# A change to a kernel

A Trainium2 kernel in Tile. Each change is traced through the code before it is run; then its result is given, and at the end why.

## The inputs

From the reference program:

~~~python
kernel_name = 'mk_seq_preln_d1_jaxref_r8_1b1e2f'
_drawn_inputs = setup_inputs
def setup_inputs(seed: int=0):
    np.random.seed(seed)
    _w = jnp.asarray
    def _L0_attn_setup():
        import jax, jax.numpy as jnp
        import numpy as np
        B, T, D = (2, 256, 128)
        H = 16
        HD = D // H
        key = jax.random.key(seed)
        ks = jax.random.split(key, 6)
        s = D ** (-0.5)
        x = jax.random.normal(ks[0], (B, T, D), dtype=jnp.float32)
        Wq = jax.random.normal(ks[1], (D, D), dtype=jnp.float32) * s
        Wk = jax.random.normal(ks[2], (D, D), dtype=jnp.float32) * s
        Wv = jax.random.normal(ks[3], (D, D), dtype=jnp.float32) * s
        Wo = jax.random.normal(ks[4], (D, D), dtype=jnp.float32) * s
        bo = jnp.zeros((D,), dtype=jnp.float32)
        return {'x': x, 'Wq': Wq, 'Wk': Wk, 'Wv': Wv, 'Wo': Wo, 'bo': bo}
    _L0_attn_in = _L0_attn_setup()
    def _L0_ffn_setup():
        import jax, jax.numpy as jnp
        import numpy as np
        TEMPERATURE = 1.0
        TOPK = 2
        key = jax.random.key(seed)
        ks = jax.random.split(key, 6)
        S, B, H, F, E = (256, 4, 128, 512, 8)
        x = jax.random.normal(ks[0], (S, B, H), dtype=jnp.float32)
        gate_w = jax.random.normal(ks[1], (E, H), dtype=jnp.float32) * (1.0 / np.sqrt(H))
        w1 = jax.random.normal(ks[2], (E, H, F), dtype=jnp.float32) * (1.0 / np.sqrt(H))
        b1 = jnp.zeros((E, F), dtype=jnp.float32)
        w2 = jax.random.normal(ks[3], (E, F, H), dtype=jnp.float32) * (1.0 / np.sqrt(F))
        b2 = jnp.zeros((E, H), dtype=jnp.float32)
        return {'x': x, 'gate_w': gate_w, 'w1': w1, 'b1': b1, 'w2': w2, 'b2': b2}
    _L0_ffn_in = _L0_ffn_setup()
    _d = {'L0_attn_x': _L0_attn_in['x'], 'L0_attn_Wq': _L0_attn_in['Wq'], 'L0_attn_Wk': _L0_attn_in['Wk'], 'L0_attn_Wv': _L0_attn_in['Wv'], 'L0_attn_Wo': _L0_attn_in['Wo'], 'L0_attn_bo': _L0_attn_in['bo'], 'L0_ffn_gate_w': _L0_ffn_in['gate_w'], 'L0_ffn_w1': _L0_ffn_in['w1'], 'L0_ffn_b1': _L0_ffn_in['b1'], 'L0_ffn_w2': _L0_ffn_in['w2'], 'L0_ffn_b2': _L0_ffn_in['b2']}
    _x0 = _d['L0_attn_x']
    _d['L0_attn_x'] = jax.random.normal(jax.random.fold_in(jax.random.key(seed), 1), (8, 512, 128), dtype=_x0.dtype)
    del _x0
    return _d
def setup_inputs(seed=0):
    import zlib
    import numpy as np
    out = dict(_drawn_inputs(seed))
    spreads = {'L0_attn_bo': (0.0, 0.1), 'L0_ffn_b1': (0.0, 0.274), 'L0_ffn_b2': (0.0, 0.1)}
    factors = {}
    for name, (base, spread) in spreads.items():
        noise = np.random.default_rng([zlib.crc32(name.encode()), seed]).standard_normal(out[name].shape)
        drawn = base * np.exp(spread * noise) if base else spread * noise
        out[name] = jnp.asarray(drawn.astype(out[name].dtype))
    for name, factor in factors.items():
        out[name] = (out[name] * factor).astype(out[name].dtype)
    return out
~~~

## The kernel

This version passes the check below. Parts that the changes do not touch are left out, as marked.

~~~python
from contextlib import ExitStack
import concourse.bass as bass
import concourse.tile as tile
from concourse import mybir
from concourse.bass import ts
from concourse.masks import make_identity
from concourse._compat import with_exitstack
F32 = mybir.dt.float32
I32 = mybir.dt.int32
BF16 = mybir.dt.bfloat16
AF = mybir.ActivationFunctionType
ALU = mybir.AluOpType
AX = mybir.AxisListType
PSUM = bass.MemoryType.PSUM
DRAM = bass.MemoryType.DRAM
P = 128
EPS = 1e-5
NEG = -1e30
BIG, SMALL = 2.0 ** 24, 2.0 ** -27
@with_exitstack
def preln_attn_moe(ctx: ExitStack, tc: tile.TileContext, x, wq, wk, wv, wo, bo,
                   gate_w, w1, b1, w2, b2, out):
    nc = tc.nc
    V = nc.vector
    B, T, D = x.shape
    E, _, F = w1.shape
    H, HD = 16, 8
    NT = T // P
    G, HG = 4, 4
    NP = H // 2
    FC = F // P
    SCALE = HD ** -0.5
    KS = 72
    KO = KS + 2
    LEVELS = ((96, 1, 4), (KO, 4, 4), (KO + 8, 16, 4), (KO + 10, 64, 2))
    LEAD = 0.55
    WARM = (40, 75, 4)
    XB = 3
    S_UNITS = (
# ... lines 40 to 43 left out
    T_UNITS = (
# ... lines 45 to 48 left out
    GROUPS = ((0, 1, 2, 3, 4, 5, 6), (7,))
    def tiles_of(n):
        return (2 * n * T + E * (P - 1)) // P
    def sure_tiles(n):
        return -(-(2 * n * T - E * (P - 1)) // P)
    STEPS = []
# ... lines 55 to 57 left out
        given = sum(m for j, _, m, _ in STEPS if j == k)
        STEPS.append((k, b, tiles_of(n) - given if last else sure_tiles(n) // 4 * 4 - given, last))
    MAXT = max(m for _, _, m, _ in STEPS)
    WROW = F + FC + D
    XROW = D + 2
    NTOK = max(len(g) for g in GROUPS) * T
    ROOM = (len(GROUPS[0]) * T + P, T)
    SPARE = E - 1
    const = ctx.enter_context(tc.tile_pool(name="const", bufs=1))
    work = ctx.enter_context(tc.tile_pool(name="work", bufs=2))
    small = ctx.enter_context(tc.tile_pool(name="small", bufs=2))
    dram = ctx.enter_context(tc.tile_pool(name="dram", bufs=2, space=DRAM))
    slots = ctx.enter_context(tc.tile_pool(name="slots", bufs=1, space=DRAM))
    ps_sc = ctx.enter_context(tc.tile_pool(name="ps_sc", bufs=4, space=PSUM))
    ps_mm = ctx.enter_context(tc.tile_pool(name="ps_mm", bufs=3, space=PSUM))
    ps_o = ctx.enter_context(tc.tile_pool(name="ps_o", bufs=1, space=PSUM))
    idle_bf = const.tile([P, 2 * P], BF16, tag="idlebf", name="idle_bf")
    V.memset(idle_bf, 0.0)
    def keep_warm(n, name):
        idle = ps_mm.tile([P, T], F32, tag="mm", name=f"idle_{name}")
        for _ in range(n):
            nc.tensor.matmul(
                idle[:, : 2 * P], lhsT=idle_bf[:, :P], rhs=idle_bf, start=True, stop=True
            )
    def load_x(b):
        t = const.tile([P, NT, D], F32, tag=f"x{b}", name=f"x_{b}")
        nc.sync.dma_start(out=t, in_=x[b].rearrange("(c p) d -> p c d", p=P))
        return t
    xt = {0: load_x(0)}
    def load_w(w, name):
        t = const.tile([P, D], F32, tag=name, name=name)
        nc.sync.dma_start(out=t, in_=w)
        return t
    wq_sb, wk_sb = load_w(wq, "wq_sb"), load_w(wk, "wk_sb")
    wv_sb, wo_sb = load_w(wv, "wv_sb"), load_w(wo, "wo_sb")
    bo_sb = const.tile([P, D], F32, tag="bo", name="bo_sb")
    nc.sync.dma_start(out=bo_sb, in_=bo.partition_broadcast(P))
    xt[1] = load_x(1)
    ident = const.tile([P, P], F32, tag="ident", name="ident")
    make_identity(nc, ident)
    ident_bf = const.tile([P, P], BF16, tag="identbf", name="ident_bf")
    nc.vector.tensor_copy(ident_bf, ident)
    mhalf = const.tile([P, NT], F32, tag="mhalf", name="mhalf")
    nc.gpsimd.memset(mhalf, -0.5)
    ones = const.tile([P, E], F32, tag="ones", name="ones")
    nc.vector.memset(ones, 1.0)
    rev = const.tile([P, NT, E], F32, tag="rev", name="rev")
    VC = HD + 1
    q2_buf, k2_buf, va_buf, pm_buf = [], [], [], []
    ones_bf = const.tile([P, P], BF16, tag="onesbf", name="ones_bf")
    nc.gpsimd.memset(ones_bf, 1.0)
    step = BIG / SMALL
    feature = []
    for s in range(2):
        f = const.tile([P, P], BF16, tag=f"feature{s}", name=f"feature_{s}")
        nc.gpsimd.memset(f, 0.0)
        feature.append(f)
    for k in range(2):
        nc.gpsimd.affine_select(
            out=feature[1], in_=feature[1], pattern=[[0, P]], compare_op=ALU.not_equal,
            fill=1.0, base=-(KS + k), channel_multiplier=1,
        )
    for row, size, radix in LEVELS:
        for digit in range(radix):
            of_k = 1.0 / step * step ** (digit - 1)
            of_q = -(BIG * step if digit == 0 else SMALL * step ** (2 - digit))
            for s, value in ((0, of_q), (1, of_k)):
                if digit == (radix - 1, 0)[s]:
                    continue
                f = feature[s].rearrange("p (n i) -> p n i", i=size)
                nc.gpsimd.affine_select(
                    out=f, in_=f, pattern=[[1, P // size], [0, size]],
                    compare_op=ALU.not_equal, fill=value, base=radix * row - digit,
                    channel_multiplier=-radix,
                )
    empty = const.tile([P, XROW], F32, tag="empty", name="empty")
    nc.gpsimd.memset(empty[:, :D], 0.0)
    nc.gpsimd.memset(empty[:, D : D + 1], -1.0)
    nc.gpsimd.memset(empty[:, D + 1 :], float(NTOK))
    def packed_buffers(k):
        q2 = const.tile([P, H, T], BF16, tag=f"q2{k}", name=f"q2{k}")
        k2 = const.tile([P, H, T], BF16, tag=f"k2{k}", name=f"k2{k}")
        for g in range(G):
            for s, t in enumerate((q2, k2)):
                (nc.vector if s == 0 else nc.gpsimd).tensor_copy(
                    t[64:, ts(g, HG)].rearrange("p h (t i) -> p (h t) i", i=P),
                    feature[s][64:].unsqueeze(1).to_broadcast([P - 64, HG * NT, P]),
                )
        q2_buf.append(q2)
        k2_buf.append(k2)
        va = const.tile([P, NT, H, VC], F32, tag=f"va{k}", name=f"va{k}")
        nc.gpsimd.memset(va[:, :, :, HD:], 1.0)
        va_buf.append(va)
        pm = const.tile([P, HG, 4, 4], F32, tag=f"pm{k}", name=f"pm{k}")
        nc.gpsimd.memset(pm, NEG)
        pm_buf.append(pm)
    packed_buffers(0)
    def mm_tile(name):
        return ps_mm.tile([P, T], F32, tag="mm", name=name)
    lower_bf = const.tile([P, P], BF16, tag="lowerbf", name="lower_bf")
    number = const.tile([P, MAXT, E], F32, tag="number", name="number")
    place_no = const.tile([P, MAXT], F32, tag="placeno", name="place_no")
    room = [const.tile([P, E + 1], F32, tag=f"room{k}", name=f"room{k}") for k in range(2)]
    token = const.tile([P, NT], F32, tag="token", name="token")
    gwT = const.tile([P, E], F32, tag="gwT", name="gwT")
    b1T = const.tile([P, E, FC], F32, tag="b1T", name="b1T")
    wrows = slots.tile([E, P, WROW], F32, tag="wrows", name="wrows")
    w2_sb = const.tile([P, FC * E * D], F32, tag="w2", name="w2_sb")
    xs, ys = [], []
    for k in range(2):
        n = E * ROOM[k] + SPARE * P
        xs.append(slots.tile([n, XROW], F32, tag=f"xs{k}", name=f"xs{k}"))
        ys.append(slots.tile([2 * NTOK + MAXT * P, D], F32, tag=f"ys{k}", name=f"ys{k}"))
    def setup():
# ... lines 172 to 195 left out
        gw_raw = const.tile([E, D], F32, tag="gwraw", name="gw_raw")
        nc.sync.dma_start(out=gw_raw, in_=gate_w)
        b1_raw = const.tile([E * FC, P], F32, tag="b1raw", name="b1_raw")
        nc.sync.dma_start(out=b1_raw, in_=b1.rearrange("e (c f) -> (e c) f", f=P))
        yield 0.4
        for dst, src, n in ((gwT, gw_raw, E), (b1T, b1_raw, E * FC)):
            pt = mm_tile(f"setup_{dst.name}")
            nc.tensor.transpose(pt[:, :n], src, ident[:n, :n])
            nc.vector.tensor_copy(
                dst if n == E else dst.rearrange("p e c -> p (e c)"), pt[:, :n]
            )
        pieces, after = [], []
# ... lines 208 to 215 left out
        for k, c0 in ((0, E * ROOM[0] // P), (1, 0)):
# ... lines 217 to 223 left out
        for n, (dst, src) in enumerate(pieces[:2] + after + pieces[2:]):
            yield 0.6 + 0.055 * n
            nc.sync.dma_start(out=dst, in_=src)
    def layernorm_T(src, name, t, each):
        stats = small.tile([P, NT, 6], F32, tag="stats", name=f"stats_{name}")
        mv = small.tile([P, NT, 2], F32, tag="mv", name=f"mv_{name}")
        for c in range(NT):
            nc.vector.bn_stats(stats[:, c, :], src[:, c, :])
            nc.vector.bn_aggr(mv[:, c, :], stats[:, c, :])
            yield t[0] + each * (c + 1)
        rstd = small.tile([P, NT], F32, tag="rstd", name=f"rstd_{name}")
        ve = small.tile([P, NT], F32, tag="ve", name=f"ve_{name}")
        nc.vector.tensor_scalar(ve, mv[:, :, 1], EPS, None, ALU.add)
        nc.gpsimd.tensor_tensor(rstd, ve, mhalf, ALU.pow)
        yield t[1]
        xn = work.tile(
            [P, NT, D if name[0] == "a" else XROW], F32, tag=f"xn{name[0]}", name=f"xn_{name}",
            bufs=1 if name[0] == "a" else XB,
        )
        for c in range(NT):
            nc.vector.tensor_scalar(
                xn[:, c, :D], src[:, c, :], mv[:, c, 0:1], rstd[:, c : c + 1],
                ALU.subtract, ALU.mult,
            )
            if c < NT - 1:
                yield t[1] + each * (c + 1)
        yield t[2]
        pt = mm_tile(f"xnTp_{name}")
        for c in range(NT):
            nc.tensor.transpose(pt[:, ts(c, P)], xn[:, c, :D], ident)
        xnT = work.tile([P, T], F32, tag=f"xnT{name[0]}", name=f"xnT_{name}", bufs=1)
        nc.scalar.copy(xnT, pt)
        return xn, xnT
    packed, shifted, attended, added = set(), set(), set(), set()
    def project():
        arranged = {}
        def arrange(k, groups):
            for s, w in enumerate((wq_sb, wk_sb)):
                t = const.tile([P, D], F32, tag=f"w{k}{s}", name=f"w_{k}_{s}")
                nc.scalar.copy(
                    t.rearrange("k (g d h) -> k g d h", g=groups, d=HD),
                    w.rearrange("k (g h d) -> k g d h", g=groups, d=HD),
                )
                arranged[k, s] = t
        arrange(0, G)
        keep_warm(WARM[0], "rows")
        for b in range(B):
# ... lines 271 to 278 left out
            pool, n = (slots, G) if b == 0 else (dram, 1)
            q_parts = pool.tile([n, 5, HD, H // n, T], BF16, tag=f"qparts{n}", name=f"qparts_{b}")
            k_parts = pool.tile([n, 3, HD, H // n, T], BF16, tag=f"kparts{n}", name=f"kparts_{b}")
# ... lines 282 to 284 left out
            def dense(s):
                pq[s] = mm_tile(f"pq_{b}_{s}")
                w = arranged[min(b, 1), s]
                nc.tensor.matmul(pq[s], lhsT=w, rhs=xnT, start=True, stop=True)
                part[s] = work.tile([P, 3, T], BF16, tag="part", name=f"part_{b}_{s}")
                nc.scalar.copy(part[s][:, 0, :], pq[s])
            def first_rest(s):
                rest[s] = work.tile([P, T], F32, tag="rest", name=f"rest_{b}_{s}")
                nc.vector.tensor_tensor(rest[s], pq[s], part[s][:, 0, :], ALU.subtract)
            def last_parts(s):
                nc.scalar.copy(part[s][:, 1, :], rest[s])
                (nc.vector if b == 0 else nc.gpsimd).tensor_tensor(
                    part[s][:, 2, :], rest[s], part[s][:, 1, :], ALU.subtract
                )
            queue = (nc.sync, nc.scalar if b == 0 else nc.sync)
            def to_dram(s, g):
                dst = (q_parts, k_parts)[s]
                rows = P // dst.shape[0]
                for m, at in ((3, 0), (2, 3))[: 2 - s]:
                    queue[s].dma_start(
                        out=dst[g, at : at + m].rearrange("c d h t -> (d h) c t"),
                        in_=part[s][ts(g, rows), 0:m, :],
                    )
            def pack(s, g):
                src = (q_parts, k_parts)[s]
                heads = H // src.shape[0]
                for r in range(3):
                    o = r if s == 0 else 0
                    place = (q2_buf, k2_buf)[s][b % 2][24 * r : 24 * r + 24, ts(g, heads)]
                    nc.sync.dma_start(
                        out=place,
                        in_=src[g, o : o + 3].rearrange("c d h t -> (c d) h t"),
                    )
# ... lines 318 to 330 left out
            else:
# ... lines 332 to 334 left out
                for g in range(G):
                    if g + 1 < G:
                        to_dram(0, g + 1)
                    for s in range(2):
                        pack(s, g)
                yield b - 1.18
            nc.gpsimd.tensor_tensor(
                xt[b], xt[b], bo_sb.unsqueeze(1).to_broadcast([P, NT, D]), ALU.add
            )
            assert b < 2 or (b - 2, G - 1, 2) in shifted
            yield b - 0.99
            assert b < 2 or (b - 2, G - 1) in attended
            if b > 0:
                pack(0, 0)
                pack(1, 0)
            if b > 1:
                nc.sync.dma_start(
                    out=q2_buf[b % 2][KS:KO].rearrange("p h (t i) -> p (h t) i", i=2 * P),
                    in_=idle_bf[:2].unsqueeze(1).to_broadcast([2, H * 2, 2 * P]),
                )
            packed.add(b)
# ... lines 356 to 367 left out
            if b == 0:
                keep_warm(WARM[1], "packed")
    def shifts():
        late = []
        def transposed(b, g, nh):
            pt = mm_tile(f"nmTp_{b}_{g}").bitcast(BF16)
            nc.tensor.transpose(
                pt[:32, :P], nh.rearrange("p l n u t -> p (l n u t)"), ident_bf
            )
            nmT = small.tile([32, P], BF16, tag="nmT", name=f"nmT_{b}_{g}")
            nc.scalar.copy(nmT, pt[:32, :P])
            late.append(lambda: rows(b, g, nmT))
        def rows(b, g, nmT):
            for l in range(2):
                (nc.scalar if b == 0 else nc.sync).dma_start(
                    out=q2_buf[b % 2][KS + l : KS + l + 1, HG * g : HG * g + HG],
                    in_=nmT[16 * l : 16 * l + 16],
                )
            shifted.add((b, g, 2))
        for b in range(B):
            for g in range(G):
                t0 = b - LEAD + g / G + (0.1 if b == 0 < g else 0.0)
                yield t0
                assert b in packed
                q2, k2 = q2_buf[b % 2], k2_buf[b % 2]
                pm = pm_buf[g % 2].rearrange("p (u n) t k -> p u n (t k)", u=2)
                for pr in range(2):
                    n = 2 * g + pr
                    for i, unit in enumerate(S_UNITS):
                        yield t0 + (3 * pr + i) / 24
                        for v, bank in enumerate(unit):
                            ps = ps_sc.tile(
# ... lines 400 to 428 left out
                nm = small.tile([P, 2, 2, NT], F32, tag="nm", name=f"nm_{b}_{g}")
                for odd in range(2):
                    nc.vector.tensor_reduce(
                        nm.rearrange("p u n (a o) -> p (u n) a o", o=2)[:, :, :, odd],
                        pm_buf[g % 2].rearrange("p h (o a) k -> p h o a k", o=2)[:, :, odd],
                        AX.X, ALU.max, negate=True,
                    )
                nh = small.tile([P, 2, 2, 2, NT], BF16, tag="nh", name=f"nh_{b}_{g}")
                nu = nm.rearrange("p u n t -> p n u t")
                V.tensor_copy(nh[:, 0], nu)
                V.tensor_tensor(nh[:, 1], nu, nh[:, 0], ALU.subtract)
                late.append(lambda b=b, g=g, nh=nh: transposed(b, g, nh))
        while late:
            late.pop(0)()
            yield B - LEAD + 0.05
    indirect = [None]
    def in_order(ins):
        if indirect[0] is not None:
            tc.add_manual_dep(
                ins.ins, indirect[0].ins.name,
                mybir.DependencyInfo(
                    mybir.DependencyClass.NoSync, mybir.DependencyReason.DATA
                ),
                reason="what GpSimd was given before goes first",
            )
        indirect[0] = ins
    def attend():
        products, late, on = [], [], {}
        po = ps_o.tile([P, T], F32, tag="po", name="po")
        V.memset(po, 0.0)
        def go_on():
            ready = late[:1]
            del late[:1]
            if products:
                products.pop(0)()
            for step in ready:
                step()
        def at_cols(pt, unit, u, at, W):
            v = u if len(unit) == 2 else 0
            return pt[:, v, at : at + W]
        def product(b, g, pts, unit, first, last):
            va = va_buf[b % 2]
            for j in sorted({j for bank in unit for _, j, _ in bank}):
                W = T - j * P
                for pr in range(2):
                    for bank in unit:
                        for u, i, at in bank:
                            if i != j:
                                continue
                            h = 2 * pr + u
                            nc.tensor.matmul(
                                po[32 * h : 32 * h + VC, j * P :],
                                lhsT=va[:, j, HG * g + h, :],
                                rhs=at_cols(pts[pr], unit, u, at, W),
                                start=(first and j == 0), stop=(last and j == 2),
                            )
            if last:
                ob = work.tile([P, T], F32, tag="ob", name=f"ob_{b}_{g}", bufs=1)
                nc.scalar.copy(ob, po)
                late.append(lambda: divide(b, ob, g))
                if g == G - 1:
                    added.add(b)
        def divide(b, ob, g):
            if g == 0:
                on[b] = work.tile([P, NT, D], F32, tag="on", name=f"on_{b}", bufs=1)
# ... lines 494 to 497 left out
            rd = small.tile([P, NT * HG], F32, tag="rd", name=f"rd_{b}_{g}")
# ... lines 499 to 509 left out
        def out_T(b):
            pt = mm_tile(f"oTp_{b}")
            for t in range(NT):
                nc.tensor.transpose(pt[:, ts(t, P)], on[b][:, t, :], ident)
            oT = work.tile([P, T], F32, tag="oT", name=f"oT_{b}", bufs=1)
            nc.scalar.copy(oT, pt)
            late.append(lambda: out_project(b, oT))
        def out_project(b, oT):
            pp = mm_tile(f"pp_{b}")
            for t in range(NT):
                nc.tensor.matmul(
                    pp[:, ts(t, P)], lhsT=oT[:, ts(t, P)], rhs=wo_sb, start=True,
                    stop=True,
                )
            nc.vector.tensor_tensor(
                xt[b], pp.rearrange("p (c d) -> p c d", c=NT), xt[b], ALU.add
            )
        for b in range(B):
            for g in range(G):
# ... lines 529 to 531 left out
                for i, unit in enumerate(T_UNITS):
                    pts = []
                    for pr in range(2):
                        yield b + g / G + (2 * i + pr + 0.5) / 24
                        n = 2 * g + pr
                        pt = work.tile(
                            [P, 2, T], F32, tag="pt", name=f"pt_{b}_{n}_{i}", bufs=6
                        )
                        for v, bank in enumerate(unit):
                            ps = ps_sc.tile(
                                [P, T], F32, tag="sc", name=f"st_{b}_{n}_{i}_{v}"
                            )
                            for u, j, at in bank:
# ... lines 545 to 549 left out
                                if j < NT - 1:
                                    nc.tensor.matmul(
                                        ps[:, at + P : at + T - j * P],
                                        lhsT=k2[:KO, h, k], rhs=q2[:KO, h, (j + 1) * P :],
                                        start=False, stop=True, skip_group_check=True,
                                    )
                            nc.scalar.activation(pt[:, v, :], ps, AF.Exp, scale=SCALE)
                        pts.append(pt)
                        go_on()
                    products.append(lambda b=b, g=g, pts=pts, unit=unit, i=i: product(
# ... lines 560 to 566 left out
    gate = const.tile([P, B, 2, NT], F32, tag="gate", name="gate")
    pick = const.tile([P, B, 2, NT * E], F32, tag="pick", name="pick")
    xn2, carry, slot, owner, begin = {}, {}, {}, {}, {}
    row_no, slot_no, given = {}, {}, {}
    scatters, gathers = {}, {0: [], 1: []}
    def route():
        for b in range(B):
# ... lines 574 to 576 left out
            step = 0.012 if b >= B - 2 else 0.018 if given_out else 0.025
            def soon(steps=1.0, step=step):
                now[0] += steps * step
                return now[0]
# ... lines 581 to 592 left out
            def t8(tag, dtype=F32):
                return small.tile([P, NT, E], dtype, tag=tag, name=f"{tag}_{b}", bufs=1)
            def t1(tag):
                return small.tile([P, NT], F32, tag=tag, name=f"{tag}_{b}", bufs=1)
            def wide(a):
                return a.unsqueeze(2).to_broadcast([P, NT, E])
# ... lines 599 to 637 left out
            before = small.tile([P, NT + 1, E], BF16, tag="before", name=f"before_{b}")
# ... lines 639 to 667 left out
            mine = small.tile([P, 2, NT * E], F32, tag="mine", name=f"mine_{b}", bufs=1)
# ... lines 669 to 674 left out
            place = small.tile([P, 2 * NT], F32, tag="place", name=f"place_{b}", bufs=1)
# ... lines 676 to 678 left out
            slot[b] = small.tile([P, 2 * NT], I32, tag="slot", name=f"slot_{b}", bufs=XB)
# ... lines 680 to 690 left out
    def dispatch(s, soon):
# ... lines 692 to 695 left out
        def row(tag, dtype=F32, n=E):
            return small.tile([P, n], dtype, tag=tag, name=f"{tag}_{s}", bufs=1)
        def kept(tag, shape, dtype):
            return const.tile(shape, dtype, tag=f"{tag}{s}", name=f"{tag}_{s}")
# ... lines 700 to 709 left out
        first = row("first")
# ... lines 711 to 728 left out
        past = small.tile([P, m, E], F32, tag="past", name=f"past_{s}", bufs=1)
# ... lines 730 to 752 left out
        if not last:
# ... lines 754 to 759 left out
            else:
                given[k] = const.tile([P, E], F32, tag=f"given{k}", name=f"given_{k}")
                V.tensor_copy(given[k], taken)
        if k == 0 and last:
            fill = small.tile([1, E], I32, tag="fill", name=f"fill_{s}", bufs=1)
# ... lines 765 to 782 left out
    def scatter(k, b, t):
        sent = scatters[b] = []
        for i in range(NT):
            for j in range(2):
                ins = nc.gpsimd.indirect_dma_start(
# ... lines 788 to 790 left out
                    ),
                    in_=xn2[b][:, i, :], in_offset=None,
                )
                in_order(ins)
# ... lines 795 to 810 left out
    def when(s, i):
        t0, pace = TILES_AT[s]
        return t0 + pace * i
    def experts():
        tiles = [(s, i) for s, step in enumerate(STEPS) for i in range(step[2])]
        wt, yo, at, xg, to, expert = {}, {}, {}, {}, {}, {}
        spare_k = k2_buf[0].rearrange("p h t -> p (h t)").bitcast(F32)
        HALF, XGS = H * T // 2 // WROW, H * T // 2 // (4 * XROW)
        WTS = 2 * HALF
        def w1_place(j):
            spare = (q2_buf[0], k2_buf[1])[j // HALF].rearrange("p h t -> p (h t)").bitcast(F32)
            return spare[:, ts(j % HALF, WROW)]
        fetched = [0, 0, 0]
        def quad(s, i):
            first = i - i % 4
            return first, min(4, STEPS[s][2] - first)
        def after(s, i):
            return when(s, quad(s, i)[0]) >= B
        def ahead(s, i):
            if not after(s, i):
                return 3
            late = [a for a in tiles if after(*a)].index((s, i))
            return min(WTS - 3, WTS // 2 - 2 + late)
        def behind(s, i):
            return 2 if after(s, i) else 1
        def fetch_to(n):
            while fetched[0] < min(n, len(tiles)):
# ... lines 838 to 851 left out
                else:
                    wt[s, i] = work.tile(
# ... lines 854 to 860 left out
        def second(s, i, hT):
            first, m = quad(s, i)
            if i == first:
                yo[s, first] = work.tile([P, 4, D], F32, tag="yo", name=f"yo_{s}_{i}")
# ... lines 865 to 874 left out
        def goals(s, i):
# ... lines 876 to 878 left out
            other = small.tile([P, 4], F32, tag="other", name=f"other_{s}_{i}")
# ... lines 880 to 883 left out
            goal = small.tile([P, 4], F32, tag="goal", name=f"goal_{s}_{i}")
# ... lines 885 to 888 left out
            if last:
                gap = small.tile([P, 4], F32, tag="gap", name=f"gap_{s}_{i}")
# ... lines 891 to 895 left out
            to[s, first] = small.tile([P, 4], I32, tag="to", name=f"to_{s}_{i}", bufs=3)
            V.tensor_copy(to[s, first][:, :m], goal[:, :m])
        def store(s, i):
            k, b, _, last = STEPS[s]
            first, m = quad(s, i)
            ins = nc.gpsimd.indirect_dma_start(
# ... lines 902 to 904 left out
                ),
                in_=yo[s, first][:, i - first, :], in_offset=None,
            )
            in_order(ins)
            for other in sent[k]:
                tc.declare_no_dep(
                    ins.ins, other, reason="every slot has its own row, or one nobody reads"
                )
            sent[k].append(ins.ins)
            if last and i == STEPS[s][2] - 1:
                tiled[k] = sent[k]
        def gather(s, i):
# ... lines 917 to 921 left out
            else:
                t = work.tile([P, 4, XROW], F32, tag="xg", name=f"xg_{s}_{i}")
# ... lines 924 to 929 left out
            for j in range(m):
# ... lines 931 to 934 left out
                for o in GROUPS[k]:
                    for other in scatters.get(o, ()):
# ... lines 937 to 940 left out
                        else:
                            tc.add_manual_dep(
# ... lines 943 to 949 left out
        def transposed(s, i):
            first, m = quad(s, i)
            _, found = nc.values_load_multi_w_load_instructions(
                begin[s][0:1, first : first + m], engines=[mybir.EngineType.PE],
                min_val=0, max_val=(E - 1) * D,
                skip_runtime_bounds_check_because="a count, and its maximum is clamped",
            )
            for j in range(m):
                at[s, first + j] = found[j]
            pt = mm_tile(f"xgTp_{s}_{i}")
            for j in range(m):
                nc.tensor.transpose(pt[:, ts(j, P)], xg[s, i][:, j, :D], ident)
            t = work.tile([P, T], F32, tag="xgT", name=f"xgT_{s}_{i}")
            nc.scalar.copy(t[:, : m * P], pt[:, : m * P])
            return t
        quads = [(s, i) for s, i in tiles if quad(s, i)[0] == i]
        turned = {}
        def loads():
            t = 0
            for s, i in quads:
                t = max(t, when(s, i + 1) - (0.22 if after(s, i) else 0.28))
                yield t
                while s not in row_no or STEPS[s][1] not in scattered:
                    t += 0.01
                    yield t
                gather(s, i)
        def turns():
            for s, i in quads:
                yield when(s, i + 1) - min(0.05, 1.3 * TILES_AT[s][1])
                turned[s, i] = transposed(s, i)
                yield when(s, i + 1) + 0.3 * TILES_AT[s][1]
                goals(s, i)
# ... lines 982 to 986 left out
        for n, (s, i) in enumerate(tiles):
            first, m = quad(s, i)
            yield when(s, i + 1)
            if after(s, i):
                ph = ps_sc.tile([P, T], F32, tag="sc", name=f"ph_{s}_{i}")
                hT = work.tile([P, 2, T], F32, tag="pt", name=f"hT_{s}_{i}", bufs=6)
                hT = hT[:, 0, :].rearrange("p (c t) -> p c t", c=FC)
            else:
                ph = mm_tile(f"ph_{s}_{i}")
                hT = work.tile([P, FC, P], F32, tag="hT", name=f"hT_{s}_{i}")
# ... lines 997 to 1019 left out
        for part in late:
# ... lines 1021 to 1024 left out
    def sums():
        t, done = 0, []
        def store(left):
            while len(done) > left:
                b, c, n = done.pop(0)
                nc.sync.dma_start(
                    out=out[b].rearrange("(c p) d -> p c d", p=P)[:, c : c + n],
                    in_=xt[b][:, c : c + n],
                )
        for k, group in enumerate(GROUPS):
# ... lines 1035 to 1038 left out
            def load(n):
# ... lines 1040 to 1043 left out
                for j in range(2):
# ... lines 1045 to 1050 left out
                    for other in tiled[k]:
                        tc.add_manual_dep(
# ... lines 1053 to 1079 left out
    TILES_AT = ((3.3, 0.24), (5.35, 0.12), (7.5, 0.055), (8.4, 0.03), (9.1, 0.03))
    ORDERED = {
# ... lines 1082 to 1094 left out
_INS = ['L0_attn_x', 'L0_attn_Wq', 'L0_attn_Wk', 'L0_attn_Wv', 'L0_attn_Wo', 'L0_attn_bo',
        'L0_ffn_gate_w', 'L0_ffn_w1', 'L0_ffn_b1', 'L0_ffn_w2', 'L0_ffn_b2']
_OUTS = [((8, 512, 128), 'float32')]
def kernel(**inputs):
# ... lines 1099 to 1105 left out
    for name in _INS:
        a = _np.ascontiguousarray(inputs[name])
        arrays[f"in_{name}_dram"] = a
        args.append(nc.dram_tensor(f"in_{name}_dram", a.shape, _mybir.dt.from_np(a.dtype), kind="ExternalInput").ap())
    for i, (shape, dtype) in enumerate(_OUTS):
        dt = _mybir.dt.from_np(_np.dtype(dtype))
        args.append(nc.dram_tensor(f"out_{i}_dram", shape, dt, kind="ExternalOutput").ap())
# ... lines 1113 to 1117 left out
~~~

## The check

Each version is built for the chip and then run in the instruction-level simulator with its race detector on. The run must end, and the outputs must be finite and agree with the reference within bounds. A version can fail by a data race, a semaphore race, a deadlock, NaN or inf, wrong values, a read of memory that it has not written, or a refusal by the build. The simulator fills memory that was never written with NaN and refuses most reads of bytes that still belong to an earlier tile. Tile gives a tile its slot at its first write; tiles of one tag take their slots in the order in which the code first writes them, while other ready work may be reordered; a deadlock over slots is found when the kernel is built.

## Change 1, to the kernel above

~~~diff
--- before.py
+++ after.py
@@ -32,7 +32,7 @@
     SCALE = HD ** -0.5
     KS = 72
     KO = KS + 2
-    LEVELS = ((96, 1, 4), (KO, 4, 4), (KO + 8, 16, 4), (KO + 10, 64, 2))
+    KF = KO + 11
     LEAD = 0.55
     WARM = (40, 75, 4)
     XB = 3
@@ -103,33 +103,49 @@
     nc.vector.memset(ones, 1.0)
     rev = const.tile([P, NT, E], F32, tag="rev", name="rev")
     VC = HD + 1
-    q2_buf, k2_buf, va_buf, pm_buf = [], [], [], []
+    q2_buf, k2_buf, va_buf, pm_buf, nh_buf = [], [], [], [], []
     ones_bf = const.tile([P, P], BF16, tag="onesbf", name="ones_bf")
     nc.gpsimd.memset(ones_bf, 1.0)
     step = BIG / SMALL
+    VALUES = ((-BIG * step, -SMALL * step, -SMALL, 0.0), (0.0, 1.0 / step, 1.0, step))
     feature = []
-    for s in range(2):
-        f = const.tile([P, P], BF16, tag=f"feature{s}", name=f"feature_{s}")
-        nc.gpsimd.memset(f, 0.0)
+    for s, eng in enumerate((nc.vector, nc.gpsimd)):
+        v = const.tile([P, 4], F32, tag=f"digit{s}", name=f"digit_{s}")
+        for digit in range(4):
+            nc.gpsimd.memset(v[:, digit : digit + 1], VALUES[s][digit])
+        f = const.tile([P, NT, P], BF16, tag=f"feature{s}", name=f"feature_{s}")
+        eng.tensor_tensor(
+            f[96:, 0, :].rearrange("p (n r) -> p n r", r=4),
+            ident[96:, 96:].unsqueeze(2).to_broadcast([32, 32, 4]),
+            v[96:].unsqueeze(1).to_broadcast([32, 32, 4]), ALU.mult,
+        )
+        low = slice(64, 96)
+        part = []
+        for size, n, c0 in ((4, 8, KO), (16, 2, KO + 8)):
+            t = const.tile([P, P], F32, tag=f"digits{s}{size}", name=f"digits_{s}_{size}")
+            eng.tensor_tensor(
+                t[low].rearrange("p (n r i) -> p n r i", n=n, r=4),
+                ident[low, c0 : c0 + n].unsqueeze(2).unsqueeze(3).to_broadcast([32, n, 4, size]),
+                v[low].unsqueeze(1).unsqueeze(3).to_broadcast([32, n, 4, size]), ALU.mult,
+            )
+            part.append(t)
+        eng.tensor_tensor(part[0][low], part[0][low], part[1][low], ALU.add)
+        two = (v[low, 0:4:3], v[low, 0:2])[s]
+        eng.tensor_tensor(
+            part[1][low].rearrange("p (r i) -> p r i", r=2),
+            ident[low, KF - 1 : KF].unsqueeze(2).to_broadcast([32, 2, 64]),
+            two.unsqueeze(2).to_broadcast([32, 2, 64]), ALU.mult,
+        )
+        if s == 1:
+            eng.tensor_scalar(
+                part[1][low], part[1][low], ident[low, KS : KS + 1],
+                ident[low, KS + 1 : KS + 2], ALU.add, ALU.add,
+            )
+        eng.tensor_tensor(
+            f[low], part[0][low].unsqueeze(1).to_broadcast([32, NT, P]),
+            part[1][low].unsqueeze(1).to_broadcast([32, NT, P]), ALU.add,
+        )
         feature.append(f)
-    for k in range(2):
-        nc.gpsimd.affine_select(
-            out=feature[1], in_=feature[1], pattern=[[0, P]], compare_op=ALU.not_equal,
-            fill=1.0, base=-(KS + k), channel_multiplier=1,
-        )
-    for row, size, radix in LEVELS:
-        for digit in range(radix):
-            of_k = 1.0 / step * step ** (digit - 1)
-            of_q = -(BIG * step if digit == 0 else SMALL * step ** (2 - digit))
-            for s, value in ((0, of_q), (1, of_k)):
-                if digit == (radix - 1, 0)[s]:
-                    continue
-                f = feature[s].rearrange("p (n i) -> p n i", i=size)
-                nc.gpsimd.affine_select(
-                    out=f, in_=f, pattern=[[1, P // size], [0, size]],
-                    compare_op=ALU.not_equal, fill=value, base=radix * row - digit,
-                    channel_multiplier=-radix,
-                )
     empty = const.tile([P, XROW], F32, tag="empty", name="empty")
     nc.gpsimd.memset(empty[:, :D], 0.0)
     nc.gpsimd.memset(empty[:, D : D + 1], -1.0)
@@ -137,12 +153,6 @@
     def packed_buffers(k):
         q2 = const.tile([P, H, T], BF16, tag=f"q2{k}", name=f"q2{k}")
         k2 = const.tile([P, H, T], BF16, tag=f"k2{k}", name=f"k2{k}")
-        for g in range(G):
-            for s, t in enumerate((q2, k2)):
-                (nc.vector if s == 0 else nc.gpsimd).tensor_copy(
-                    t[64:, ts(g, HG)].rearrange("p h (t i) -> p (h t) i", i=P),
-                    feature[s][64:].unsqueeze(1).to_broadcast([P - 64, HG * NT, P]),
-                )
         q2_buf.append(q2)
         k2_buf.append(k2)
         va = const.tile([P, NT, H, VC], F32, tag=f"va{k}", name=f"va{k}")
@@ -151,7 +161,35 @@
         pm = const.tile([P, HG, 4, 4], F32, tag=f"pm{k}", name=f"pm{k}")
         nc.gpsimd.memset(pm, NEG)
         pm_buf.append(pm)
+        nh = const.tile([P, P], BF16, tag=f"nh{k}", name=f"nh{k}")
+        nc.gpsimd.memset(nh, 0.0)
+        nh_buf.append(nh)
     packed_buffers(0)
+    def low_rows(k, queue):
+        for s, t in enumerate((q2_buf[k], k2_buf[k])):
+            queue.dma_start(
+                out=t[KS:KF],
+                in_=feature[s][KS:KF].rearrange("p c i -> p (c i)").unsqueeze(1).to_broadcast(
+                    [KF - KS, H, T]
+                ),
+            )
+    def high_rows(k, s, g, copy):
+        copy(
+            (q2_buf, k2_buf)[s][k][96:, ts(g, HG)].rearrange("p h (t i) -> p (h t) i", i=P),
+            feature[s][96:, 0:1, :].to_broadcast([32, HG * NT, P]),
+        )
+    last_exp = [None]
+    def in_turn(ins, paced=False):
+        tc.keep_in_program_order(ins)
+        if paced and last_exp[0] is not None:
+            tc.add_manual_dep(
+                ins.ins, last_exp[0].ins.name,
+                mybir.DependencyInfo(
+                    mybir.DependencyClass.Sync, mybir.DependencyReason.DATA
+                ),
+                reason="indirect transfers keep the pace of attention",
+            )
+        return ins
     def mm_tile(name):
         return ps_mm.tile([P, T], F32, tag="mm", name=name)
     lower_bf = const.tile([P, P], BF16, tag="lowerbf", name="lower_bf")
@@ -197,6 +235,12 @@
         nc.sync.dma_start(out=gw_raw, in_=gate_w)
         b1_raw = const.tile([E * FC, P], F32, tag="b1raw", name="b1_raw")
         nc.sync.dma_start(out=b1_raw, in_=b1.rearrange("e (c f) -> (e c) f", f=P))
+        yield -0.35
+        low_rows(1, nc.sync)
+        for g in range(G):
+            for s in range(2):
+                yield -0.3 + 0.06 * (2 * g + s)
+                high_rows(1, s, g, nc.scalar.copy)
         yield 0.4
         for dst, src, n in ((gwT, gw_raw, E), (b1T, b1_raw, E * FC)):
             pt = mm_tile(f"setup_{dst.name}")
@@ -225,6 +269,7 @@
             yield 0.6 + 0.055 * n
             nc.sync.dma_start(out=dst, in_=src)
     def layernorm_T(src, name, t, each):
+        by_vector = name in ("a0", f"f{B - 1}")
         stats = small.tile([P, NT, 6], F32, tag="stats", name=f"stats_{name}")
         mv = small.tile([P, NT, 2], F32, tag="mv", name=f"mv_{name}")
         for c in range(NT):
@@ -234,17 +279,19 @@
         rstd = small.tile([P, NT], F32, tag="rstd", name=f"rstd_{name}")
         ve = small.tile([P, NT], F32, tag="ve", name=f"ve_{name}")
         nc.vector.tensor_scalar(ve, mv[:, :, 1], EPS, None, ALU.add)
-        nc.gpsimd.tensor_tensor(rstd, ve, mhalf, ALU.pow)
+        in_turn(nc.gpsimd.tensor_tensor(rstd, ve, mhalf, ALU.pow))
         yield t[1]
         xn = work.tile(
             [P, NT, D if name[0] == "a" else XROW], F32, tag=f"xn{name[0]}", name=f"xn_{name}",
             bufs=1 if name[0] == "a" else XB,
         )
         for c in range(NT):
-            nc.vector.tensor_scalar(
+            ins = (nc.vector if by_vector else nc.gpsimd).tensor_scalar(
                 xn[:, c, :D], src[:, c, :], mv[:, c, 0:1], rstd[:, c : c + 1],
                 ALU.subtract, ALU.mult,
             )
+            if not by_vector:
+                in_turn(ins)
             if c < NT - 1:
                 yield t[1] + each * (c + 1)
         yield t[2]
@@ -266,6 +313,7 @@
                 )
                 arranged[k, s] = t
         arrange(0, G)
+        low_rows(0, nc.scalar)
         keep_warm(WARM[0], "rows")
         for b in range(B):
             yield b - 1.8
@@ -276,6 +324,9 @@
                 xt[b], f"a{b}", (b - 1.70, b - 1.50, b - 1.41), 0.025
             )
             yield b - 1.36
+            if b == 0:
+                for s, g in ((0, 0), (1, 0), (0, 1)):
+                    high_rows(0, s, g, V.tensor_copy)
             pool, n = (slots, G) if b == 0 else (dram, 1)
             q_parts = pool.tile([n, 5, HD, H // n, T], BF16, tag=f"qparts{n}", name=f"qparts_{b}")
             k_parts = pool.tile([n, 3, HD, H // n, T], BF16, tag=f"kparts{n}", name=f"kparts_{b}")
@@ -293,9 +344,11 @@
                 nc.vector.tensor_tensor(rest[s], pq[s], part[s][:, 0, :], ALU.subtract)
             def last_parts(s):
                 nc.scalar.copy(part[s][:, 1, :], rest[s])
-                (nc.vector if b == 0 else nc.gpsimd).tensor_tensor(
+                ins = (nc.vector if b == 0 else nc.gpsimd).tensor_tensor(
                     part[s][:, 2, :], rest[s], part[s][:, 1, :], ALU.subtract
                 )
+                if b > 0:
+                    in_turn(ins)
             queue = (nc.sync, nc.scalar if b == 0 else nc.sync)
             def to_dram(s, g):
                 dst = (q_parts, k_parts)[s]
@@ -338,20 +391,22 @@
                     for s in range(2):
                         pack(s, g)
                 yield b - 1.18
-            nc.gpsimd.tensor_tensor(
+                for s, g in ((1, 1), (0, 2), (1, 2), (0, 3)):
+                    high_rows(0, s, g, V.tensor_copy)
+            in_turn(nc.gpsimd.tensor_tensor(
                 xt[b], xt[b], bo_sb.unsqueeze(1).to_broadcast([P, NT, D]), ALU.add
-            )
+            ))
             assert b < 2 or (b - 2, G - 1, 2) in shifted
             yield b - 0.99
             assert b < 2 or (b - 2, G - 1) in attended
-            if b > 0:
-                pack(0, 0)
-                pack(1, 0)
             if b > 1:
                 nc.sync.dma_start(
                     out=q2_buf[b % 2][KS:KO].rearrange("p h (t i) -> p (h t) i", i=2 * P),
                     in_=idle_bf[:2].unsqueeze(1).to_broadcast([2, H * 2, 2 * P]),
                 )
+            if b > 0:
+                pack(0, 0)
+                pack(1, 0)
             packed.add(b)
             yield b - 0.85
             assert b < 2 or b - 2 in added
@@ -366,23 +421,24 @@
                 pv.rearrange("p (n d) -> p n d", d=HD),
             )
             if b == 0:
+                high_rows(0, 1, 3, nc.scalar.copy)
                 keep_warm(WARM[1], "packed")
     def shifts():
         late = []
         def transposed(b, g, nh):
             pt = mm_tile(f"nmTp_{b}_{g}").bitcast(BF16)
-            nc.tensor.transpose(
-                pt[:32, :P], nh.rearrange("p l n u t -> p (l n u t)"), ident_bf
-            )
+            nc.tensor.transpose(pt[:, :P], nh, ident_bf)
             nmT = small.tile([32, P], BF16, tag="nmT", name=f"nmT_{b}_{g}")
             nc.scalar.copy(nmT, pt[:32, :P])
             late.append(lambda: rows(b, g, nmT))
         def rows(b, g, nmT):
             for l in range(2):
-                (nc.scalar if b == 0 else nc.sync).dma_start(
+                ins = (nc.gpsimd if b == 0 else nc.sync).dma_start(
                     out=q2_buf[b % 2][KS + l : KS + l + 1, HG * g : HG * g + HG],
                     in_=nmT[16 * l : 16 * l + 16],
                 )
+                if b == 0:
+                    in_turn(ins)
             shifted.add((b, g, 2))
         for b in range(B):
             for g in range(G):
@@ -390,7 +446,7 @@
                 yield t0
                 assert b in packed
                 q2, k2 = q2_buf[b % 2], k2_buf[b % 2]
-                pm = pm_buf[g % 2].rearrange("p (u n) t k -> p u n (t k)", u=2)
+                pm = pm_buf[g % 2].rearrange("p (n u) t k -> p u n (t k)", u=2)
                 for pr in range(2):
                     n = 2 * g + pr
                     for i, unit in enumerate(S_UNITS):
@@ -426,32 +482,23 @@
                             keep_warm(WARM[2], f"{g}_{pr}_{i}")
                         if late:
                             late.pop(0)()
-                nm = small.tile([P, 2, 2, NT], F32, tag="nm", name=f"nm_{b}_{g}")
-                for odd in range(2):
-                    nc.vector.tensor_reduce(
-                        nm.rearrange("p u n (a o) -> p (u n) a o", o=2)[:, :, :, odd],
-                        pm_buf[g % 2].rearrange("p h (o a) k -> p h o a k", o=2)[:, :, odd],
-                        AX.X, ALU.max, negate=True,
-                    )
-                nh = small.tile([P, 2, 2, 2, NT], BF16, tag="nh", name=f"nh_{b}_{g}")
-                nu = nm.rearrange("p u n t -> p n u t")
-                V.tensor_copy(nh[:, 0], nu)
-                V.tensor_tensor(nh[:, 1], nu, nh[:, 0], ALU.subtract)
+                nm = small.tile([P, HG * NT], F32, tag="nm", name=f"nm_{b}_{g}")
+                nc.vector.tensor_reduce(
+                    nm, pm_buf[g % 2].rearrange("p h t k -> p (h t) k"), AX.X, ALU.max,
+                    negate=True,
+                )
+                nh = nh_buf[g % 2]
+                nm = nm.rearrange("p (h o a) -> p h o a", o=2, a=2)
+                hi, lo = (
+                    nh[:, ts(l, HG * NT)].rearrange("p (h a o) -> p h o a", a=2, o=2)
+                    for l in range(2)
+                )
+                in_turn(nc.gpsimd.tensor_copy(hi, nm))
+                in_turn(nc.gpsimd.tensor_tensor(lo, nm, hi, ALU.subtract))
                 late.append(lambda b=b, g=g, nh=nh: transposed(b, g, nh))
         while late:
             late.pop(0)()
             yield B - LEAD + 0.05
-    indirect = [None]
-    def in_order(ins):
-        if indirect[0] is not None:
-            tc.add_manual_dep(
-                ins.ins, indirect[0].ins.name,
-                mybir.DependencyInfo(
-                    mybir.DependencyClass.NoSync, mybir.DependencyReason.DATA
-                ),
-                reason="what GpSimd was given before goes first",
-            )
-        indirect[0] = ins
     def attend():
         products, late, on = [], [], {}
         po = ps_o.tile([P, T], F32, tag="po", name="po")
@@ -553,7 +600,7 @@
                                         lhsT=k2[:KO, h, k], rhs=q2[:KO, h, (j + 1) * P :],
                                         start=False, stop=True, skip_group_check=True,
                                     )
-                            nc.scalar.activation(pt[:, v, :], ps, AF.Exp, scale=SCALE)
+                            last_exp[0] = nc.scalar.activation(pt[:, v, :], ps, AF.Exp, scale=SCALE)
                         pts.append(pt)
                         go_on()
                     products.append(lambda b=b, g=g, pts=pts, unit=unit, i=i: product(
@@ -791,7 +838,7 @@
                     ),
                     in_=xn2[b][:, i, :], in_offset=None,
                 )
-                in_order(ins)
+                in_turn(ins, paced=True)
                 for other in sent + [a for o in GROUPS[k] if o < b for a in scatters[o]] + (
                     cleared if k == 0 else []
                 ):
@@ -905,7 +952,7 @@
                 ),
                 in_=yo[s, first][:, i - first, :], in_offset=None,
             )
-            in_order(ins)
+            in_turn(ins, paced=True)
             for other in sent[k]:
                 tc.declare_no_dep(
                     ins.ins, other, reason="every slot has its own row, or one nobody reads"
~~~

### Trace

1. Hunks in order.
- `LEVELS` goes, and `KF = KO + 11` = 85 comes in.
- `feature[s]` is rebuilt as [P, NT, P] BF16 from `ident` times the new `digit{s}` tiles, with scratch tiles `digits{s}{size}`.
- `packed_buffers` loses its copies into `t[64:]` and gains `nh{k}`.
- `low_rows`, `high_rows`, `last_exp` and `in_turn` are new.
- `setup` fills buffer 1.
- `layernorm_T` normalises on GpSimd except for "a0" and the last "f".
- `project` fills buffer 0, and the zeroing of `KS:KO` moves before `pack`.
- `shifts` changes the head order of `pm`, builds `nh` on GpSimd, transposes 128 columns, and sends b = 0 rows from GpSimd.
- `in_order` becomes `in_turn(paced=True)` for scatter and store.

2. Feature values. The old digits of k were 0, 1/step, 1, step. The old digits of q were -BIG·step, -SMALL·step, -SMALL, 0. `VALUES` holds the same eight numbers. The old select hit where n = radix·(p - row) + digit. The new size-1 product puts digit r of group n on partition 96+n, column 4n+r, which is the same place. For size 4, partitions 74..81 give 8·4·4 = 128 columns. For size 16, partitions 82 and 83 give 2·4·16 = 128. Row 84 takes (v0, v3) for q and (v0, v1) for k, matching radix 2. Rows 72 and 73 of k get 1 through the two pointer scalars. These values are equivalent to the old ones.

3. Order within the build. Is `part[1]` overwritten while still needed? `part[0][low] + part[1][low]` precedes the 64-wide product into `part[1][low]`, and Tile orders that write after the read. All operands start at partition 64, or all at 96, so the two SBUF inputs of each VectorE operation share a quadrant. The scalars `ident[low, KS : KS + 1]` are F32 [32,1]. `feature[96:, 1:]` stays unwritten, but `high_rows` reads only `0:1`. No fault arises here.

4. Which rows of q2 and k2 get written now? The removed loop wrote `t[64:, ts(g, HG)]`, partitions 64..127 of every head, from a feature tile whose background was memset to 0. So rows 85..95 held zeros in the passing kernel. The replacements are:
- `low_rows`: `out=t[KS:KF]`, partitions 72..84 (13 rows).
- `high_rows`: `[96:, ts(g, HG)]`, partitions 96..127.
- `pack`: `24 * r : 24 * r + 24`, r = 0, 1, 2, partitions 0..71.
- the zeroing: `[KS:KO]`, partitions 72 and 73.
- `rows`: `KS + l`, partitions 72 and 73.

The union is 0..84 and 96..127. Partitions 85..95, eleven rows of each of the four buffers, have no writer in the printed code. `feature[s]` does have zeros in those rows, since `f[low]` covers 64..95, but nothing moves them to q2 or k2.

5. Does anything read rows 85..95? The off-diagonal matmul takes `k2[:KO, h, k]` and `q2[:KO, h, (j + 1) * P :]`, rows 0..73, with no mask. The causal mask lives in rows 74..84 and 96..127, so the diagonal score must contract both ranges. An operand takes its partitions from dim 0, which steps exactly one row (the Trainium skill, SBUF page). One matmul covering 84 and 96 therefore also covers 85..95. That matmul is in lines 545 to 549, left out. Five lines hold the head, the key slice and one matmul call, and the diff does not touch them. A loop over two row ranges cannot be excluded, but it would double the diagonal work for nothing the printed code needs. The score matmul of `shifts` (in 400 to 428) is also unseen and is constrained the same way if it masks the diagonal.

6. Could the bytes hold zeros anyway? q2 and k2 are in `const` with bufs=1 and a tag each, so nothing of this kernel filled them earlier. `w1_place` and `spare_k` reuse them only for late experts. The simulator's fill is NaN, a zero on the other side would not help, and both operands lack these rows. If the full-height matmul is there, its first run at b = 0, g = 0 meets unwritten memory on every schedule.

7. Coverage of heads by `high_rows`. Buffer 0 has (0,0), (1,0), (0,1), then (1,1), (0,2), (1,2), (0,3), then (1,3) on ScalarE: eight calls, all groups. Buffer 1 gets eight calls in `setup` from -0.3 to 0.12. The group needed first for b = 1 comes at about 0.45. Whether `packed_buffers(1)` precedes them is in lines 172 to 195, left out.

8. Shifts. The old `pm` head was (u n), and `nh` was reordered to (n u). The new `pm` view is (n u), and `nm` keeps (h t). The old time index mapped o·2+a to a·2+o; the new `hi` and `lo` views do the same. So column l·16 + h·4 + t equals the old order. Columns 32..127 of `nh` are memset to zero, so the 128-column transpose is initialised. It writes 128 BF16 columns in one bank, with unit step and an even count. `nmT` reads 32 rows of it. Correct.

9. GpSimd operations. The moved compute operations are `tensor_scalar` on `xt`, `tensor_copy`/`tensor_tensor` on `nm` and `nh`. All operands are in SBUF, so the ban on GpSimd touching PSUM is not met. The `hi` to `lo` dependence stays on the same partitions and is traced by Tile.

10. Could the program order on GpSimd deadlock? `xn_f` has XB = 3 slots, and its write now shares ordered GpSimd with the scatters that read older slots. The cycle needs `xn` of batch b+3 traced before the scatter of b. The calls that place scatters are left out (680 to 690). `last_exp` always names an instruction traced earlier, so that edge points backward. Nothing printed shows a cycle.

11. Weighing. Steps 2, 3, 8 and 9 find sound equivalents, and step 10 is open but unsupported. Step 4 shows eleven rows losing their only writer, and step 5 shows the masked score needing a contiguous span across them. That would be met at the first masked score matmul, before any output, on any order. The forecast is a read of never-written SBUF, with NaN as its neighbouring label. The residual doubt is the unseen diagonal matmul.

Verdict before the run: it reads memory that it has not written, or goes out of bounds (chance of passing: 27 in 100).

### Result

The version read memory that it had not written, or went out of bounds.

~~~text
RuntimeError: Attempt to read data for sbuf tensor q20_140 (id: 29) accessed memory that's partially uninitialized
~~~

## Trying a fix

Step 4 found this fault. The message's `q20_140` is `q2_buf[0]`; its unwritten part is likely partitions 85..95, between `KF` = 85 and 96. Its 140 and 29 are identifiers, not rows. `low_rows` must carry the zeros of `feature` up to 96, in all four buffers.

~~~diff
--- before.py
+++ after.py
@@ -169,7 +169,7 @@
         for s, t in enumerate((q2_buf[k], k2_buf[k])):
             queue.dma_start(
-                out=t[KS:KF],
-                in_=feature[s][KS:KF].rearrange("p c i -> p (c i)").unsqueeze(1).to_broadcast(
-                    [KF - KS, H, T]
+                out=t[KS:96],
+                in_=feature[s][KS:96].rearrange("p c i -> p (c i)").unsqueeze(1).to_broadcast(
+                    [96 - KS, H, T]
                 ),
             )
~~~

Each DMA now writes 24 rows, 72..95, next to the 32 rows of `high_rows`, so 72..127 is covered. `f[low]` has written the source in all four chunks, and rows 85..95 hold zeros because `ident` is zero there in the columns used. No tile grows and no write overlap is added. The remaining risk is a fault that the early stop hid, in the new GpSimd order, the `nh` columns or the left-out score lines. Chance of passing: 83 in 100.

The patched version passed the check.

The pass confirms that carrying the zeros to row 95 closes the fault, though the patched version was not run on a chip. The patch cures it: eleven rows per head gain real zeros, and both calls of `low_rows` share the line, so no other place needs mending. It gives up nothing of the change except that each transfer is 24 rows rather than 13. Which instruction made the read stays unseen.

## Why change 1 failed

The rule comes from the check's own terms: a version can fail by a read of memory that it has not written. A row that adds nothing to a sum must still be written in both operands if the matmul spans it, with a zero in at least one and a finite value in the other. Before the change, the removed loop in `packed_buffers` wrote these rows: it copied `feature[s][64:]` into `t[64:, ts(g, HG)]`, padding rows included.

On a chip those rows would add products of leftover q2 and k2 bytes to the scores, a harm that is not run.

The trace in hindsight. The forecast was right, and by the real cause. Step 4 decided it, and its union of writers recounts correctly. Step 5 rested on the unseen diagonal matmul in `attend` and the score lines of `shifts`; the run and the pass after mending just the gap bear its inference out, while the exact instruction stays unnamed. Step 10's doubt over a slot cycle is answered for this build: the failing version got past building, and the patched version keeps the same GpSimd ordering. Step 7 left open whether `packed_buffers(1)` comes before the fills of buffer 1; the patched version passes with the same calls, so it does.

To carry over. When one block copy that filled a whole partition range is split into several smaller writes, add up the rows the new writes cover and compare them with the rows the contraction spans, counting padding rows that used to be zeros.
